# A change to a kernel

A Trainium2 kernel in raw Bass. Each change is traced through the code before it is run; then its result is given, and at the end why.

## The inputs

From the reference program:

~~~python
kernel_name = 'mk_macaron_d2_jaxref_r8_a08d59'
~~~

The reference program's inputs, by name, type and shape:

~~~text
L0_attn_x: float32 [8, 256, 256]
L0_attn_W_in: float32 [1024, 256]
L0_attn_conv_w: float32 [512, 4]
L0_attn_conv_b: float32 [512]
L0_attn_Wx: float32 [160, 512]
L0_attn_dt_ln_w: float32 [128]
L0_attn_b_ln_w: float32 [16]
L0_attn_c_ln_w: float32 [16]
L0_attn_Wdt: float32 [512, 128]
L0_attn_dt_bias: float32 [512]
L0_attn_A: float32 [512, 16]
L0_attn_D: float32 [512]
L0_attn_Wout: float32 [256, 512]
L0_ffn_gate_w: float32 [16, 256]
L0_ffn_w13: float32 [16, 352, 256]
L0_ffn_w2: float32 [16, 256, 176]
L0_ffn_sw13: float32 [704, 256]
L0_ffn_sw2: float32 [256, 352]
L1_attn_Wq: float32 [256, 256]
L1_attn_bq: float32 [256]
L1_attn_Wk: float32 [256, 256]
L1_attn_bk: float32 [256]
L1_attn_Wv: float32 [256, 256]
L1_attn_bv: float32 [256]
L1_attn_Wo: float32 [256, 256]
L1_attn_bo: float32 [256]
L1_ffn_SU_ug: float32 [256]
L1_ffn_SU_dp: float32 [1024]
L1_ffn_Wscale_ug: float32 [2048]
L1_ffn_Wscale_dp: float32 [256]
L1_ffn_W_up: float32 [1024, 256]
L1_ffn_W_gate: float32 [1024, 256]
L1_ffn_W_down: float32 [256, 1024]
~~~

## The kernel

This version passes the check below. Parts that the changes do not touch are left out, as marked.

~~~python
from contextlib import ExitStack
import numpy as np
import concourse.bass as bass
from concourse import mybir
F32 = mybir.dt.float32
F32R = mybir.dt.float32r
ALU = mybir.AluOpType
ACT = mybir.ActivationFunctionType
AX_X = mybir.AxisListType.X
P = 128
BATCH, SEQ, HID = 8, 256, 256
TOK = BATCH * SEQ
# ... lines 13 to 15 left out
KB = HID // P
# ... lines 17 to 24 left out
IN, NST, KCONV, RANK = 512, 16, 4, 128
IB = IN // P
XP = RANK + 2 * NST
HEADS, HD = 16, 16
MASKED = -1e30
class Sem:
    def __init__(self, k, name, per=0, credit=0, passes=0, total=0):
        self.per, self.key = per, k.kind + name
        key = self.key
        if key in k.used:
            self.sem, self.base = k.used[key]
        else:
            self.sem, self.base = k.ctx.enter_context(k.nc.semaphore(key)), credit
            if credit:
                k.credits.append(self)
        k.used[key] = self.sem, self.base + (total or passes * per)
    def at(self, count, it=0):
        v = it * self.per + (count + self.base)
        assert not isinstance(v, int) or v > 0, (self.key, count, it)
        return v
class Kern:
    def __init__(self, nc, ctx):
        self.nc, self.ctx, self.kind, self.credits, self.used = nc, ctx, "", [], {}
        self.base = 20480
        self.psum = ctx.enter_context(nc.psum_tensor("psum", [P, 8, 512], F32))
        self.X = self.keep("X", [P, TILES, HID])
# ... lines 51 to 57 left out
        self.xst = self.keep("x_stage", [P, 2, 2, HID])
# ... lines 59 to 62 left out
        self.half = self.keep("minus_half", [P, 16])
# ... lines 64 to 74 left out
        self.s_half = Sem(self, "half")
# ... lines 76 to 79 left out
    def at(self, name, shape, dt, off):
        return self.nc.alloc_sbuf_tensor_at(name, list(shape), dt, offset=off)
    def keep(self, name, shape, dt=F32):
        t = self.at(name, shape, dt, self.base)
        self.base += -(-4 * int(np.prod(shape[1:])) // 32) * 32
        return t
class Arena:
    def __init__(self, k, tag):
        self.k, self.tag, self.off = k, tag, k.arena
    def new(self, name, shape, dt=F32, over=None):
        off = self.off if over is None else over
        t = self.k.at(self.tag + name, shape, dt, off)
        end = off + -(-4 * int(np.prod(shape[1:])) // 32) * 32
# ... lines 93 to 96 left out
    at = tile * P
# ... lines 98 to 114 left out
class Tail:
# ... lines 116 to 118 left out
        self.two = False
# ... lines 120 to 152 left out
        c, self.two = NCH - 1, True
# ... lines 154 to 170 left out
        self.two = False
    def bank(self, p=1):
# ... lines 173 to 242 left out
        for kb in range(KB):
# ... lines 244 to 271 left out
    def choose(self, e, c, bank, part=None):
# ... lines 273 to 311 left out
    def store_gates(self, e, table, chunks=range(NCH)):
        for c in chunks:
            cols = slice(c * CHUNK, (c + 1) * CHUNK)
# ... lines 315 to 318 left out
    def sync(self, e):
# ... lines 320 to 323 left out
        for p in range(2):
            e.wait_ge(self.s_add.sem, self.s_add.at(p + 1, NCH - 1))
            rows = slice((TILES - 4 + 2 * p) * P, (TILES - 2 + 2 * p) * P)
# ... lines 327 to 329 left out
    def pool(self, e, c, slot):
        if slot in (0, 2) and not self.last:
# ... lines 332 to 336 left out
            if c < self.by_act:
                e.tensor_tensor(k.rs[:, p, :], k.rs[:, p, :], k.half[:, 0:2], ALU.pow).then_inc(self.s_pw.sem, 1)
# ... lines 339 to 342 left out
            else:
                e.tensor_tensor(k.rs[:, p, :], k.rs[:, p, :], k.half[:, 0:2], ALU.pow).then_inc(self.s_rs.sem, 1)
# ... lines 345 to 398 left out
class Glu:
    WCOLS = 2 * KB * P + HID
# ... lines 401 to 412 left out
    def __init__(self, k, tag, sizes, pack, gates, before, tail, handed=False):
# ... lines 414 to 417 left out
        self.tiles, G = sum(sizes), max(sizes)
        self.G = G
        self.before, self.tail = before, tail
# ... lines 421 to 493 left out
    def first(self, e, tiles=None):
# ... lines 495 to 501 left out
    def piece(self, e, j):
# ... lines 503 to 506 left out
        at, cols = i % self.PIECES, slice(c * CHUNK, (c + 1) * CHUNK)
# ... lines 508 to 543 left out
    def gu(self, e, j):
# ... lines 545 to 552 left out
        cols = slice(c * CHUNK, (c + 1) * CHUNK)
        for half in range(2):
            for kb in range(KB):
                w = slice((half * KB + kb) * P, (half * KB + kb + 1) * P)
                m = three(e, k.psum[:, b + half, :], self.wH[slot][:, w], self.wL[slot][:, w],
                          k.xH[:, kb, cols], k.xL[:, kb, cols], kb == 0, kb == KB - 1)
            m.then_inc((self.s_gu if half else self.s_gs).sem, 1)
    def down(self, e, j):
# ... lines 561 to 564 left out
        w, slot, end = slice(2 * KB * P, 2 * KB * P + HID), self.tile(j) % self.G, t == self.sizes[g] - 1
        for n in range(4):
            rows = slice(n * P, (n + 1) * P)
            m = three(e, self.sums(n // 2)[:, (n % 2) * HID:(n % 2 + 1) * HID], self.hH[:, j % 2, rows],
# ... lines 569 to 754 left out
        t, ps = self.tail, self.k.psum
# ... lines 756 to 779 left out
        t, ps = self.tail, self.k.psum
# ... lines 781 to 833 left out
class Reentry(Entry):
# ... lines 835 to 837 left out
    def pe(self, e, j):
# ... lines 839 to 843 left out
        if self.LOGITS.get(j) == 0:
# ... lines 845 to 851 left out
class Scan:
# ... lines 853 to 868 left out
    def __init__(self, k, tag, ins, before, tail, table):
        self.k, self.ins, self.before, self.tail, self.table = k, ins, before, tail, table
# ... lines 871 to 897 left out
        W = KB * 2 * IN
# ... lines 899 to 910 left out
        at = a.off
        self.raw = new("w_raw", [P, W])
        self.wL = new("w_lo", [P, W], F32R, over=at)
        self.wH = new("w_hi", [P, W], F32R)
        self.Wx, self.Wdt, self.Wout = new("Wx", [P, IB, XP]), new("Wdt", [P, IN]), new("Wout", [P, IB, HID])
        self.taps, self.Dd = new("taps", [P, IB, KCONV, P]), new("D_diag", [P, IB, P])
        self.hp = new("conv_in", [P, 2, 2, SEQ + KCONV - 1])
# ... lines 918 to 936 left out
    def unit(q):
        c, r = divmod(q, 2 * NST)
        return c, r // NST, r % NST
    def job(self, q):
        c, r = divmod(q, self.UNITS)
        name, ahead, *half = self.JOBS.get(r, (None, 0))
        if c == NCH - 1 and r in self.LAST:
            name, ahead, *half = self.LAST[r]
        if c == 0 and r in self.START:
            name, ahead, *half = self.START[r]
        part = half[0] if half else None
# ... lines 948 to 967 left out
    def sync(self, e):
        for q in range(self.N):
            c, h, n = self.unit(q)
# ... lines 971 to 984 left out
    def early(self, e):
        e.wait_ge(self.s_load.sem, 16 * self.LOADS)
        w, step = self.raw.shape[1] // 4, self.PACE
        for n in range(4):
            if n % 2 == 0:
                e.wait_ge(self.prev.s_hL.sem, self.prev.s_hL.at(step + 1))
                step += 1
            e.tensor_copy(self.wH[:, n * w:(n + 1) * w], self.raw[:, n * w:(n + 1) * w]).then_inc(self.s_wh.sem, 1)
        e.wait_ge(self.s_wh.sem, self.s_wh.at(4))
        for n in range(4):
            if n % 2 == 0:
                e.wait_ge(self.prev.s_hL.sem, self.prev.s_hL.at(step + 1))
                step += 1
            e.tensor_tensor(self.wL[:, n * w:(n + 1) * w], self.raw[:, n * w:(n + 1) * w],
                            self.wH[:, n * w:(n + 1) * w].bitcast(F32), ALU.subtract).then_inc(self.s_wl.sem, 1)
        e.memset(self.mean[0][:], 1.0 / RANK).then_inc(self.s_one.sem, 1)
        e.memset(self.eps[:], EPS).then_inc(self.s_one.sem, 1)
        e.memset(self.hp[:, :, :, 0:KCONV - 1], 0.0).then_inc(self.s_one.sem, 1)
        for m in range(IB):
            e.wait_ge(self.prev.s_hL.sem, self.prev.s_hL.at(step + 1))
            step += 1
            for tap in range(KCONV):
                e.tensor_scalar(self.taps[:, m, tap, :], self.k.ident[:], self.cw[:, m, tap:tap + 1], None,
                                ALU.mult).then_inc(self.s_diag.sem, 1)
        for m in range(IB):
            e.tensor_scalar(self.Dd[:, m, :], self.k.ident[:], self.D[:, m:m + 1], None,
                            ALU.mult).then_inc(self.s_diag.sem, 1)
    def pool(self, e):
        def inputs(q):
            c, h, n = self.unit(q)
# ... lines 1015 to 1059 left out
    def lost(self, e, c, h):
        b, m = 2 * c + h, slice(2 * h, 2 * h + 2)
# ... lines 1062 to 1064 left out
    def step(self, e, c, h):
        b, m = 2 * c + h, slice(2 * h, 2 * h + 2)
# ... lines 1067 to 1069 left out
    def times_u(self, e, c, h):
        b, m = 2 * c + h, slice(2 * h, 2 * h + 2)
# ... lines 1072 to 1080 left out
    def first_steps(self, e):
        m = slice(0, 2)
# ... lines 1083 to 1115 left out
    def tensor(self, e):
        k, ps = self.k, self.k.psum
        def project(c, m, bank):
            cols = slice(c * CHUNK, (c + 1) * CHUNK)
            self.before.ready(e, c)
            for kb in range(KB):
                w = slice(kb * 2 * IN + m * P, kb * 2 * IN + (m + 1) * P)
# ... lines 1123 to 1125 left out
        def conv(c, m, bank, part):
            e.wait_ge(self.s_hp.sem, self.s_hp.at(4 * c + m + 1))
            for tap in range(2 * part, 2 * part + 2):
                x = e.matmul(ps[:, bank, :].rearrange("p (s t) -> p s t", s=2), self.taps[:, m, tap, :],
                             self.hp[:, m % 2, :, tap:tap + SEQ], start=(tap == 0), stop=(tap == KCONV - 1))
# ... lines 1131 to 1148 left out
        def output(c, p, bank):
            e.wait_ge(self.s_yg.sem, self.s_yg.at(2 * c + 2))
            for j in range(2):
                rows = slice((2 * p + j) * P, (2 * p + j + 1) * P)
                for ib in range(IB):
                    x = e.matmul(ps[:, bank, j * HID:(j + 1) * HID], self.yg[:, ib, rows], self.Wout[:, ib, :],
# ... lines 1155 to 1205 left out
        def spread(q):
            c, h, n = self.unit(q)
# ... lines 1208 to 1214 left out
        for q in range(self.N):
            c, h, n = self.unit(q)
# ... lines 1217 to 1229 left out
            for m in self.DIAG.get(q % self.UNITS, ()):
# ... lines 1231 to 1234 left out
        for i, bank in enumerate(self.ENDS):
# ... lines 1236 to 1238 left out
    def scalar(self, e):
        k, ps = self.k, self.k.psum
# ... lines 1241 to 1243 left out
        def first_tap(i):
            e.wait_ge(self.s_hp.sem, self.s_hp.at(i + 1))
            e.activation(self.u(0, i).rearrange("p (s t) -> p s t", s=2), self.hp[:, i % 2, :, 0:SEQ], ACT.Copy,
# ... lines 1247 to 1321 left out
        def decays(q):
            c, h, n = self.unit(q)
# ... lines 1324 to 1342 left out
        for it, bank in ((("h0", 0), 0), (("h1", 0), 1), (("v0", 0), None), (("h2", 0), 2), (("v1", 0), None),
                         (("h3", 0), 3), (("v2", 0), None), (("v3", 0), None)):
# ... lines 1345 to 1376 left out
    def vector(self, e):
        k, ps = self.k, self.k.psum
        def convolve(i):
# ... lines 1380 to 1382 left out
            for tap in range(1, KCONV):
                x, w = self.hp[:, i % 2, :, tap:tap + SEQ], self.cw[:, i, tap:tap + 1]
# ... lines 1385 to 1394 left out
        def weigh(q):
            st = self.st[q % self.NBUF]
            e.wait_ge(self.s_scan.sem, self.s_scan.at(q + 1))
            e.wait_ge(self.s_C.sem, self.s_C.at(q + 1))
            e.tensor_tensor(st[:], st[:], ps[:, 6, :].unsqueeze(1).broadcast_to([P, 2, CHUNK]), ALU.mult).then_inc(self.s_z.sem, 1)
        def gate(c, h):
            b, m = 2 * c + h, slice(2 * h, 2 * h + 2)
            e.wait_ge(self.s_y.sem, self.s_y.at(NST * (b + 1)))
            e.wait_ge(self.s_sg.sem, self.s_sg.at(4 * c + 2 * h + 2))
            if c:
                e.wait_ge(self.s_o.sem, self.s_o.at(4 * c))
            e.tensor_tensor(self.yg[:, m, :], ps[:, 4:6, :], self.sg[:, m, :], ALU.mult).then_inc(self.s_yg.sem, 1)
        def add(c, p, bank=self.BANK):
            e.wait_ge(self.s_o.sem, self.s_o.at(4 * c + 2 * p + 2))
            x = k.X[:, 4 * c + 2 * p:4 * c + 2 * p + 2, :].rearrange("p j f -> p (j f)")
            e.tensor_tensor(x, x, ps[:, bank, :], ALU.add).then_inc(self.tail.s_add.sem, 1)
        def low(c, p):
            self.tail.home = ps[:, self.BANK, :]
            self.tail.low(e, c, p)
            self.tail.home = None
        tail = self.before
        self.prev.freed(e)
        e.wait_ge(self.s_load.sem, 16 * self.LOADS)
        e.tensor_copy(self.pick[:], self.eye[:])
        for b in range(2):
            e.tensor_copy(self.bc[64:P, b, :], self.eye[64:P, 0:1].broadcast_to([64, CHUNK]))
        for i in range(IB):
            convolve(i)
        for p in range(2):
            tail.stats(e, NCH - 1, p)
        for p in range(2):
            tail.norm(e, NCH - 1, p)
        self.normed(e, 0, 0)
        tail.both(e, NCH - 1, 0)
        self.normed(e, 0, 1)
        e.memset(ps[:, 0:4, :].rearrange("p b (s t) -> p (b s) t", s=2)[:, :, 0], 0.0).then_inc(self.s_zero.sem, 1)
        e.wait_ge(self.s_nm.sem, self.s_nm.at(2))
        e.tensor_copy(self.bc[0:2 * NST, 0, :], self.wt[1][:]).then_inc(self.s_bH.sem, 1)
        self.rows_lo(e, 0)
        tail.both(e, NCH - 1, 1)
        self.first_steps(e)
        e.wait_ge(self.s_b0.sem, self.s_b0.at(1))
        e.wait_ge(self.s_dtu.sem, self.s_dtu.at(1))
        e.tensor_tensor(self.st[0][:], self.dtu[:, 0:2, :], ps[:, self.BANK, :].unsqueeze(1).broadcast_to([P, 2, CHUNK]),
                        ALU.mult).then_inc(self.s_m.sem, 1)
        for q in range(self.N):
            c, r = divmod(q, self.UNITS)
            scan(q)
            if c and r in (4, 12):
                add(c - 1, 0 if r == 4 else 1)
            if c == NCH - 1 and r in (14, 20):
                low(0, r // 20)
            weigh(q)
            if q and r % NST == 0:
                gate((q - 1) // self.UNITS, 0 if r else 1)
            if c == NCH - 1 and r in (5, 12):
                self.tail.stats(e, 0, int(r == 12))
        gate(NCH - 1, 1)
        for p in range(2):
            self.tail.stats(e, 1, p)
        for p in range(2):
            add(NCH - 1, p, self.ENDS[p])
        if not self.next:
            self.tail.final(self.tail.dve, e)
class Attention:
    UNITS = 8
    N = NCH * UNITS
    ROWS = 3 * HD + 2
    PAIRS = HEADS // 2
    JOBS = {(0, 1): ("v1", 0), (1, 1): ("q0", 1), (2, 0): ("ln0", -1), (2, 1): ("k0", 1), (3, 1): ("out1", -1),
            (4, 1): ("q1", 1), (5, 1): ("k1", 1), (6, 0): ("ln1", -1), (6, 1): ("v0", 1), (7, 1): ("out0", 0)}
    BANK = 7
    def __init__(self, k, tag, ins, before, tail, rows, fixed):
        self.k, self.ins, self.before, self.tail = k, ins, before, tail
        self.rows, self.fixed = rows, fixed
        k.kind = tag
        self.s_load, self.s_wh, self.s_wl = Sem(k, "load"), Sem(k, "wh"), Sem(k, "wl")
        self.s_fix, self.s_kept, self.s_fill = Sem(k, "fix"), Sem(k, "kept"), Sem(k, "fill")
        self.s_one, self.s_bo = Sem(k, "one"), Sem(k, "bo")
        self.s_in, self.s_hi, self.s_lo = Sem(k, "in"), Sem(k, "hi"), Sem(k, "lo")
# ... lines 1475 to 1480 stand in the diff
        self.s_vp, self.s_v = Sem(k, "vp"), Sem(k, "v")
        self.s_oH, self.s_oL, self.s_out = Sem(k, "oH"), Sem(k, "oL"), Sem(k, "out")
        self.prior, last = {}, ("v1", 0)
        for c in range(NCH):
            for u in range(self.UNITS):
                for slot in range(2):
                    job = self.job(c, u, slot)
                    if job:
                        self.prior[job], last = last, job
        self.prior["out1", NCH - 1] = last
        a = Arena(k, tag)
        new = a.new
        self.pt = new("pT", [P, 2, 3, CHUNK])
        self.p0, self.p1 = new("p0", [P, 3, 4, P]), new("p1", [P, 3, 4, SEQ])
        self.v = new("v", [P, 4, self.PAIRS, 3 * HD])
        assert a.off <= k.arena + Glu.FFN_LOW
        a.off = k.arena + Glu.FFN_LOW
        self.st = [new(f"stack{i}", [P, KB, 4, CHUNK], F32R) for i in range(2)]
        W = KB * HID
        self.wH, self.wL = new("w_hi", [P, 4 * W], F32R), new("w_lo", [P, 4 * W], F32R)
        assert a.off <= Glu.early_at(k)
        a.off = Glu.ffn_raw_at(k)
        self.raw, self.mraw = new("w_raw", [P, 4 * W]), new("mask_raw", [P, P])
        assert a.off <= k.nc.sbuf_usable_end
        own = Arena(k, tag)
        own.off = k.gate_at
        new = own.new
        self.mask, self.one = new("mask", [P, P], F32R), new("ident_r", [P, P], F32R)
        self.bo = new("bo", [P, HID])
        self.bq, self.bk, self.bv = new("bq", [P, KB]), new("bk", [P, KB]), new("bv", [P, KB])
        self.bqs = new("bq_scaled", [P, KB])
        self.nm = new("neg_max", [P, 3, 8])
        self.sum, self.rec = new("p_sum", [P, 3, 8]), new("recip", [P, 3, 8])
        assert own.off <= k.gate_at + 4 * TOK
        acc = Arena(k, tag)
        acc.off = k.acc_at
        self.fix = [acc.new(n, [64, CHUNK], t) for n, t in (("fix", F32), ("fix_hi", F32R), ("fix_lo", F32R))]
        acc.off = k.acc_at
        self.oH, self.oL = acc.new("o_hi", [P, KB, CHUNK], F32R), acc.new("o_lo", [P, KB, CHUNK], F32R)
        self.stH, self.stL = acc.new("rows_hi", [P, 2, CHUNK], F32R), acc.new("rows_lo", [P, 2, CHUNK], F32R)
    LOADS = 10
    def job(self, c, u, slot):
        name, ahead = self.JOBS.get((u, slot), (None, 0))
        if not name or name == "v1" and c == 0 or name == "out1" and c == 0 or c + ahead >= NCH:
            return None
        return name, c + ahead
    @staticmethod
# ... lines 1528 to 1533 stand in the diff
    def read(self, e):
        e.wait_ge(self.s_pv.sem, self.s_pv.at(self.N))
    def freed(self, e):
        e.wait_ge(self.s_out.sem, self.s_out.at(2 * NCH))
    def norm_of(self, c):
        return (self.tail, c) if c >= 0 else (self.before, NCH - 1)
    def guest(self, part, e, c, slot):
        tail, c = self.norm_of(c)
        tail.home = self.k.psum[:, self.BANK, :]
        {"pe": tail.pe, "act": tail.act, "low": tail.low}[part](e, c, slot)
        tail.home = None
    def load(self, e):
        i = self.ins
        for n, w in enumerate(("Wq", "Wk", "Wv", "Wo")):
            e.dma_start(self.raw[:, n * KB * HID:(n + 1) * KB * HID], i[w]).then_inc(self.s_load.sem, 16)
        for dst, name in ((self.mraw, "mask"), (self.bq, "bq"), (self.bk, "bk"), (self.bv, "bv"), (self.fix[0], "fixed")):
            e.dma_start(dst[:], i[name]).then_inc(self.s_load.sem, 16)
        e.dma_start(self.bo[:], i["bo"].partition_broadcast(P)).then_inc(self.s_load.sem, 16)
    def sync(self, e):
        self.prev.prev.freed(e)
        e.wait_ge(self.prev.s_wH.sem, self.prev.s_wH.at(FFN_TILES))
        e.wait_ge(self.prev.s_wL.sem, self.prev.s_wL.at(FFN_TILES))
        self.load(e)
        e.wait_ge(self.s_fix.sem, self.s_fix.at(2))
        for i in range(2):
            e.dma_start(self.fixed[i], self.fix[1 + i][:].bitcast(F32)).then_inc(self.s_kept.sem, 16)
        e.wait_ge(self.s_kept.sem, self.s_kept.at(32))
        for kb in range(KB):
            for half in range(2):
                r = 64 * half + 3 * HD
                e.dma_start(self.st[0][r:r + 2, kb, :, :].bitcast(F32),
                            self.fixed[0][32:34, :].unsqueeze(1).broadcast_to([2, 4, CHUNK])
                            ).then_inc(self.s_fill.sem, 16)
                for i in range(2):
                    rows = self.fixed[i][8 * kb:8 * kb + 8, :].rearrange("(m two) t -> two m t", two=2)
                    e.dma_start(self.st[1][r + i:r + i + 1, kb, :, :].bitcast(F32),
                                rows[half:half + 1, :, :]).then_inc(self.s_fill.sem, 16)
        for c in range(NCH):
            for kb in range(KB):
                n = KB * c + kb
                for i in range(2):
                    e.wait_ge(self.s_lo.sem, self.s_lo.at(2 * n + i + 1))
                    for part, tile in enumerate((self.stH, self.stL)):
                        e.dma_start(self.rows[part, i, c, kb * P:(kb + 1) * P, :],
                                    tile[:, i, :].bitcast(F32)).then_inc(self.s_row[i].sem, 16)
                for i in range(2):
                    e.wait_ge(self.s_row[i].sem, self.s_row[i].at(32 * (n + 1)))
                    if c and i == 0:
                        e.wait_ge(self.s_S.sem, self.s_S.at(8 * (c - 1) + 4 * kb + 4))
                    for part, r in zip(((0, 1, 0), (0, 0, 1))[i], (0, HD, 2 * HD)):
                        src = self.rows[part, i, c, kb * P:(kb + 1) * P, :].rearrange("(m h d) t -> h d m t", h=2, d=HD)
                        for half in range(2):
                            at = 64 * half + r
                            e.dma_start(self.st[i][at:at + HD, kb, :, :].bitcast(F32), src[half]).then_inc(self.s_stack[i][kb].sem, 16)
        if self.tail.last:
            self.tail.sync(e)
    def pool(self, e):
        def bias(c):
            e.wait_ge(self.before.s_xs.sem, self.before.s_xs.at(2, c))
            x = self.k.X[:, 4 * c:4 * c + 4, :]
            e.tensor_tensor(x, x, self.bo[:].unsqueeze(1).broadcast_to([P, 4, HID]), ALU.add).then_inc(self.s_bo.sem, 1)
        def divide(n):
            e.wait_ge(self.s_rec.sem, self.s_rec.at(n + 1))
            r = n % 3
            for at, p, w in ((0, self.p0[:, r, :, :], P), (4, self.p1[:, r, :, :], SEQ)):
                m = e.tensor_tensor(p, p, self.rec[:, r, at:at + 4].unsqueeze(2).broadcast_to([P, 4, w]), ALU.mult)
            m.then_inc(self.s_p.sem, 1)
        e.wait_ge(self.s_load.sem, self.s_load.at(16 * self.LOADS))
        for c in range(NCH - 1):
            bias(c)
        self.prev.freed(e)
        e.memset(self.v[:], 0.0).then_inc(self.s_one.sem, 1)
        divide(0)
        for n in range(self.N):
            c, u = divmod(n, self.UNITS)
            if n + 1 < self.N:
                divide(n + 1)
            if u in (0, 4):
                tail, tc = self.norm_of(c - 1)
                tail.pool(e, tc, u // 2)
            if c == 0 and u == 6:
                bias(NCH - 1)
    def vacant(self, e, job):
        name, c = self.prior[job]
        n = int(name[-1])
        if name in ("q0", "k0", "q1", "k1"):
            e.wait_ge(self.s_lo.sem, self.s_lo.at(self.block(name, c) + 1))
        elif name in ("v0", "v1"):
            e.wait_ge(self.s_v.sem, self.s_v.at(2 * c + n + 1))
        elif name in ("out0", "out1"):
            e.wait_ge(self.tail.s_add.sem, self.tail.s_add.at(n + 1, c))
        else:
            tail, c = self.norm_of(c)
            e.wait_ge(tail.s_xL.sem, tail.s_xL.at(n + 1, c))
    @staticmethod
    def block(name, c):
        return 4 * c + ("q0", "k0", "q1", "k1").index(name)
    def project(self, e, name, c, bank):
        k, which, kb = self.k, "qk".index(name[0]), int(name[1])
        cols = slice(c * CHUNK, (c + 1) * CHUNK)
        self.before.ready(e, c)
        for b in range(KB):
            wH, wL = (w[:, kb * P:(kb + 1) * P] for w in self.weight(which, b))
            m = three(e, k.psum[:, bank, :], wH, wL, k.xH[:, b, cols], k.xL[:, b, cols], b == 0, b == KB - 1)
        m.then_inc(self.s_in.sem, 1)
    def beside_pe(self, e, j):
        if j == 15:
            e.wait_ge(self.s_wl.sem, self.s_wl.at(1))
            self.project(e, "q0", 0, 4)
        if j == 16:
            self.project(e, "k0", 0, 7)
        if j == 18:
            e.wait_ge(self.s_lo.sem, self.s_lo.at(2))
    def tensor(self, e):
        k, ps = self.k, self.k.psum
        def values(c, p, bank):
            self.before.ready(e, c)
            for j in range(2):
                cols = slice(c * CHUNK + (2 * p + j) * P, c * CHUNK + (2 * p + j + 1) * P)
                for b in range(KB):
                    m = three(e, ps[:, bank, j * HID:(j + 1) * HID], k.xH[:, b, cols], k.xL[:, b, cols],
                              *self.weight(2, b), j == 0 and b == 0, j == 1 and b == KB - 1)
            m.then_inc(self.s_vp.sem, 1)
        def output(c, p):
            e.wait_ge(self.s_oL.sem, self.s_oL.at(4 * c + p + 3))
            for j in range(2):
                cols = slice((2 * p + j) * P, (2 * p + j + 1) * P)
                for b in range(KB):
                    m = three(e, ps[:, self.BANK, j * HID:(j + 1) * HID], self.oH[:, b, cols], self.oL[:, b, cols],
                              *self.weight(3, b), j == 0 and b == 0, j == 1 and b == KB - 1)
            m.then_inc(self.s_out.sem, 1)
        def job(c, u, slot):
            it = self.job(c, u, slot)
            if not it:
                return
            self.vacant(e, it)
            name, c = it
            n = int(name[-1])
            if name[0] in "qk":
                self.project(e, name, c, self.BANK)
            elif name[0] == "v":
                values(c, n, self.BANK)
            elif name[0:3] == "out":
                output(c, n)
# ... lines 1678 to 1702 stand in the diff
            m.then_inc(self.s_S.sem, 1)
        def turn(n):
            e.wait_ge(self.s_p.sem, self.s_p.at(n + 1))
            for t in range(3):
                if n and t < 2:
                    e.wait_ge(self.s_pt01.sem, self.s_pt01.at(2 * n - 1 + t))
                elif n:
                    e.wait_ge(self.s_pt2.sem, self.s_pt2.at(n))
                for x in range(4):
                    if t == 2:
                        block = self.p1[:, n % 3, x, P:]
                    elif x % 2:
                        block = self.p1[:, n % 3, 2 * t + x // 2, 0:P]
                    else:
                        block = self.p0[:, n % 3, 2 * t + x // 2, :]
# ... lines 1718 to 1726 stand in the diff
                    if t == 0 and x % 2 == 0:
# ... lines 1728 to 1741 stand in the diff
        self.project(e, "q1", 0, 3)
        self.project(e, "k1", 0, 4)
        scores(1)
        self.prev.taken(e, NCH - 1)
        values(0, 0, 5)
        values(0, 1, self.BANK)
        for n in range(self.N):
            c, u = divmod(n, self.UNITS)
            if n + 2 < self.N:
                scores(n + 2)
            job(c, u, 0)
            if n == 0:
                e.wait_ge(self.s_lo.sem, self.s_lo.at(4))
                e.wait_ge(self.s_v.sem, self.s_v.at(1))
            turn(n)
            if n:
                weigh(n - 1)
            job(c, u, 1)
        weigh(self.N - 1)
        self.next.gu(e, 0)
        c = NCH - 1
        self.vacant(e, ("out1", c))
        output(c, 1)
    def beside_act(self, e, j):
        W = KB * HID
        if j == 12:
            e.wait_ge(self.s_load.sem, self.s_load.at(16 * self.LOADS))
            e.activation(self.wH[:, 0:W], self.raw[:, 0:W], ACT.Copy, scale=HD ** -0.5)
        if j == 13:
            e.activation(self.wH[:, W:], self.raw[:, W:], ACT.Copy).then_inc(self.s_wh.sem, 1)
        if j == 16:
            self.rows_hi(e, "q0", 0, 4)
        if j == 17:
            self.rows_hi(e, "k0", 0, 7)
    def beside_dve(self, e, j):
        W = KB * HID
        if j == 13:
            e.wait_ge(self.s_load.sem, self.s_load.at(16 * self.LOADS))
            e.tensor_scalar(self.bqs[:], self.bq[:], HD ** -0.5, None, ALU.mult)
            e.tensor_copy(self.mask[:], self.mraw[:])
            e.tensor_copy(self.one[:], self.k.ident[:])
            e.tensor_copy(self.fix[1][:], self.fix[0][:]).then_inc(self.s_fix.sem, 1)
            e.wait_ge(self.s_fix.sem, self.s_fix.at(1))
            e.tensor_tensor(self.fix[2][:], self.fix[0][:], self.fix[1][:].bitcast(F32),
                            ALU.subtract).then_inc(self.s_fix.sem, 1)
        if j == 14:
            e.wait_ge(self.s_wh.sem, self.s_wh.at(1))
            e.scalar_tensor_tensor(self.wL[:, 0:W], self.raw[:, 0:W], HD ** -0.5, self.wH[:, 0:W].bitcast(F32),
                                   ALU.mult, ALU.subtract)
            e.tensor_tensor(self.wL[:, W:], self.raw[:, W:], self.wH[:, W:].bitcast(F32),
                            ALU.subtract).then_inc(self.s_wl.sem, 1)
        if j == 16:
            self.rows_lo(e, "q0", 0, 4)
        if j == 17:
            self.rows_lo(e, "k0", 0, 7)
    def rows_hi(self, e, name, c, bank):
        n, i, kb = self.block(name, c), "qk".index(name[0]), int(name[1])
        e.wait_ge(self.s_in.sem, self.s_in.at(n + 1))
        if n >= 2:
            e.wait_ge(self.s_row[i].sem, self.s_row[i].at(32 * (n // 2)))
        bias = (self.bqs, self.bk)[i]
        e.activation(self.stH[:, i, :], self.k.psum[:, bank, :], ACT.Identity,
                     bias=bias[:, kb:kb + 1]).then_inc(self.s_hi.sem, 1)
    def rows_lo(self, e, name, c, bank):
        n, i, kb = self.block(name, c), "qk".index(name[0]), int(name[1])
        e.wait_ge(self.s_hi.sem, self.s_hi.at(n + 1))
        bias = (self.bqs, self.bk)[i]
        e.scalar_tensor_tensor(self.stL[:, i, :], self.k.psum[:, bank, :], bias[:, kb:kb + 1],
                               self.stH[:, i, :].bitcast(F32), ALU.add, ALU.subtract).then_inc(self.s_lo.sem, 1)
    def scalar(self, e):
        k, ps = self.k, self.k.psum
        def values_out(c, p, bank):
            e.wait_ge(self.s_vp.sem, self.s_vp.at(2 * c + p + 1))
            if c:
                e.wait_ge(self.s_pv.sem, self.s_pv.at(8 * c - 2 + 2 * p))
            else:
                e.wait_ge(self.s_one.sem, self.s_one.at(1))
            v = self.v[:, 2 * p:2 * p + 2, :, :].rearrange("p a m (z d) -> p (a m) z d", d=HD)[:, :, 0:3:2, :]
            e.activation(v, ps[:, bank, :].rearrange("p (a z d) -> p a z d", z=2, d=HD), ACT.Copy).then_inc(self.s_v.sem, 1)
        def out_hi(m):
            c, kb, b, _ = self.unit(2 * m + 1)
# ... lines 1823 to 1825 left out
            e.activation(self.oH[:, kb, b * SEQ:(b + 1) * SEQ], ps[:, 6, 0:SEQ], ACT.Identity,
                         bias=self.bv[:, kb:kb + 1]).then_inc(self.s_oH.sem, 1)
# ... lines 1828 to 1839 left out
        def exps(n, part):
# ... lines 1841 to 1851 left out
            for x in range(4):
                m = e.activation(self.p1[:, n % 3, x, :], ps[:, 1 + x // 2, x % 2 * SEQ:(x % 2 + 1) * SEQ], ACT.Exp,
                                 bias=self.nm[:, n % 3, 4 + x:5 + x], accum_out=self.sum[:, n % 3, 4 + x:5 + x])
            m.then_inc(self.s_exp.sem, 1)
# ... lines 1856 to 1888 left out
    def vector(self, e):
        k, ps = self.k, self.k.psum
        def out_lo(m):
            c, kb, b, _ = self.unit(2 * m + 1)
            e.wait_ge(self.s_oH.sem, self.s_oH.at(m + 1))
            at = slice(b * SEQ, (b + 1) * SEQ)
            e.scalar_tensor_tensor(self.oL[:, kb, at], ps[:, 6, 0:SEQ], self.bv[:, kb:kb + 1],
# ... lines 1896 to 1921 left out
        def recip(n):
            e.wait_ge(self.s_exp.sem, self.s_exp.at(n + 1))
# ... lines 1924 to 1966 left out
class Prep:
    NB = 2 * INTER // 512
    UP = HID ** -0.5
    DOWN = INTER ** -0.5
    def __init__(self, k, ins, pack, moe):
# ... lines 1972 to 1984 left out
        self.ug, self.dn = new("ug", [P, KB, 2 * INTER]), new("dn", [P, FFN_TILES, HID])
        self.had = new("had", [P, P])
        self.su, self.sd = new("su", [P, KB]), new("sd", [P, FFN_TILES])
        self.cu, self.cd = new("cu", [P, 2 * INTER]), new("cd", [P, HID])
        self.t1 = new("t1", [P, 2, 512])
        self.sum = new("sum", [P, KB, 512])
        self.d = [new("d", [P, FFN_TILES, HID]), self.dn]
# ... lines 1992 to 2048 left out
        for kb, op in enumerate((ALU.add, ALU.subtract)):
# ... lines 2050 to 2052 left out
        for kb in range(KB):
# ... lines 2054 to 2057 left out
    def pool(self, e):
        step = self.PACE
        e.wait_ge(self.s_ev.sem, self.s_ev.at(self.NB + 2))
        for stage, h in enumerate((1, 2, 4)):
# ... lines 2062 to 2066 left out
            for to, op in enumerate((ALU.add, ALU.subtract)):
                e.wait_ge(self.moe.s_hL.sem, self.moe.s_hL.at(step + 1))
                step += 1
                for x in range(2):
                    rows, cols = (slice(x * n, (x + 1) * n), slice(0, f)) if h < 4 else (slice(0, 1), slice(x * f, (x + 1) * f))
# ... lines 2072 to 2081 left out
        for t in range(0, FFN_TILES, 2):
# ... lines 2083 to 2085 left out
            e.tensor_tensor(self.d[1][:, t:t + 2, :], self.d[1][:, t:t + 2, :],
                            self.cd[:].unsqueeze(1).broadcast_to([P, 2, HID]), ALU.mult).then_inc(self.s_d.sem, 1)
def program(nc, ins, out, stages=6):
    with ExitStack() as ctx:
# ... lines 2090 to 2095 left out
        rows = nc.dram_tensor("attn_rows", [2, 2, NCH, HID, CHUNK], F32, kind="Internal").ap()
# ... lines 2097 to 2126 left out
        def _(e):
            for s in k.credits:
                e.sem_inc(s.sem, s.base)
            e.dma_start(k.ident[:], ins["ident"]).then_inc(k.s_const.sem, 16)
            entry.chunk(e, 0)
            e.dma_start(k.gw[:], ins["gate_w"]).then_inc(k.s_const.sem, 16)
            e.dma_start(k.fold[:], ins["add_parts"]).then_inc(k.s_const.sem, 16)
            moe.first(e, range(1))
            entry.chunk(e, 1)
            moe.first(e, range(1, 2))
            for c in range(2, NCH):
                entry.chunk(e, c)
            moe.first(e, range(2, MOE_G))
            prep.load(e)
            def meanwhile(e):
                prep.store(e)
                parts[1].load(e)
            moe.sync(e, meanwhile)
            for p in parts[1:]:
                p.sync(e)
        @block.gpsimd
        def _(e):
            e.memset(k.half[:], -0.5).then_inc(k.s_half.sem, 1)
            e.wait_ge(k.s_half.sem, k.s_half.at(1))
            entry.pool(e)
            prep.pool(e)
            parts[1].early(e)
            for p in parts:
                p.pool(e)
        @block.vector
        def _(e):
            entry.vector(e)
            e.wait_ge(k.s_const.sem, 48)
            e.tensor_copy(k.gwp[:, :, 0:NEXP], k.gw[:]).then_inc(k.s_init.sem, 1)
            e.wait_ge(k.s_init.sem, k.s_init.at(1))
            e.tensor_tensor(k.gwp[:, :, NEXP:], k.gw[:], k.gwp[:, :, 0:NEXP].bitcast(F32),
                            ALU.subtract).then_inc(k.s_init.sem, 1)
            for p in parts:
                p.vector(e)
        @block.scalar
        def _(e):
            for p in [entry] + parts:
                p.scalar(e)
        @block.tensor
        def _(e):
            e.wait_ge(k.s_const.sem, 48)
            for p in [entry] + parts:
                p.tensor(e)
def blocks(w, n=P):
    return w.reshape(-1, n, w.shape[-1]).transpose(1, 0, 2)
def layout(inputs):
    a = {n: np.asarray(v) for n, v in inputs.items()}
    f32 = np.float32
    out = {"x": a["L0_attn_x"], "ident": np.eye(P, dtype=f32)}
    out["add_parts"] = np.tile(np.eye(NEXP, dtype=f32), (2, 1))
    out["gate_w"] = blocks(a["L0_ffn_gate_w"].T)
    w13, sw13 = a["L0_ffn_w13"], a["L0_ffn_sw13"]
    full, own = MOE_TILES * P, 2 * EINT
    parts = []
    for half in range(2):
        w = np.zeros((full, HID), f32)
        w[:own] = sw13[half * own:(half + 1) * own]
        w[own:FEAT] = w13[:, half * EINT:(half + 1) * EINT, :].reshape(-1, HID)
        parts.append(w.reshape(MOE_TILES, P, KB, P).transpose(0, 3, 2, 1).reshape(MOE_TILES, P, KB * P))
    d = np.zeros((full, HID), f32)
    d[:own] = a["L0_ffn_sw2"].T
    d[own:FEAT] = a["L0_ffn_w2"].transpose(0, 2, 1).reshape(-1, HID)
    parts.append(d.reshape(MOE_TILES, P, HID))
    out["moe_pack"] = np.concatenate(parts, axis=2)
    out["ones"] = np.ones(CHUNK, f32)
    out["W_in"] = blocks(a["L0_attn_W_in"].T).reshape(P, -1)
    out["Wx"] = blocks(a["L0_attn_Wx"].T)
    out["Wdt"] = a["L0_attn_Wdt"].T
    out["Wout"] = blocks(a["L0_attn_Wout"].T)
    out["conv_w"] = blocks(a["L0_attn_conv_w"])
    for name in ("conv_b", "dt_bias", "D"):
        out[name] = a["L0_attn_" + name].reshape(-1, P).T
    out["A"] = blocks(a["L0_attn_A"])
    out["dt_ln"] = a["L0_attn_dt_ln_w"].reshape(P, 1)
    out["bc_ln"] = np.concatenate([a["L0_attn_b_ln_w"], a["L0_attn_c_ln_w"]]).reshape(2 * NST, 1)
# ... lines 2207 to 2216 stand in the diff
    fixed = np.zeros((64, CHUNK), f32)
    fixed[:HEADS] = np.tile(-slopes[:, None] * (SEQ - 1 - np.arange(SEQ, dtype=f32))[None, :], (1, 2))
    fixed[32:] = 1.0
    out["fixed"] = fixed
    out["mask"] = np.where(np.arange(P)[None, :] > np.arange(P)[:, None], MASKED, 0.0).astype(f32)
    had = np.ones((1, 1), f32)
    while had.shape[0] < P:
        had = np.block([[had, had], [had, -had]])
    out["had"] = had
    out["ffn_ug"] = blocks(np.concatenate([a["L1_ffn_W_gate"].T, a["L1_ffn_W_up"].T], axis=1))
    out["ffn_dn"] = blocks(a["L1_ffn_W_down"].T)
    out["su_ug"] = a["L1_ffn_SU_ug"].reshape(-1, P).T
    out["su_dp"] = a["L1_ffn_SU_dp"].reshape(-1, P).T
    out["c_ug"] = np.concatenate([a["L1_ffn_Wscale_ug"][INTER:], a["L1_ffn_Wscale_ug"][:INTER]])
    out["c_dp"] = a["L1_ffn_Wscale_dp"]
    return {n: np.ascontiguousarray(v, dtype=v.dtype) for n, v in out.items()}
def kernel(**inputs):
    import concourse.bacc as bacc
    from concourse.bass_utils import run_bass_kernel_spmd
    nc = bacc.Bacc("TRN2", target_bir_lowering=False, num_devices=1)
    arrays = layout(inputs)
    ins = {n: nc.dram_tensor(n, list(v.shape), mybir.dt.from_np(v.dtype), kind="ExternalInput").ap()
           for n, v in arrays.items()}
    out = nc.dram_tensor("out", [BATCH, SEQ, HID], F32, kind="ExternalOutput").ap()
    program(nc, ins, out)
    return run_bass_kernel_spmd(nc, [arrays], core_ids=[0]).results[0]["out"]
~~~

## The check

Each version is built for the chip and then run in the instruction-level simulator with its race detector on. The run must end, and the outputs must be finite and agree with the reference within bounds. A version can fail by a data race, a semaphore race, a deadlock, NaN or inf, wrong values, a read of memory that it has not written, or a refusal by the build. The simulator fills memory that was never written with NaN and refuses most reads of bytes that still belong to an earlier tile. The race detector takes semaphore waits and drains, with what follows from them, as order. Queue order serves between TensorE's matmuls and transposes, except in the row-tile case below; on another engine it does not order a compute instruction's write after an earlier compute instruction's read, whatever the distance. It also counts as data races, when nothing orders them, two engines on one PSUM bank and 32-partition quadrant, reads included; two matmuls from different row tiles of one tiling mode into one bank and quadrant; and two Pool instructions in which different Q7 cores both read or both write the same 16 partitions, the cores being counted from each operand's start partition. A wait on an engine's compute instruction covers its earlier compute instructions. Most reads of SBUF or PSUM bytes last written under another tensor's name are refused, padding included.

## Change 1, to the kernel above

~~~diff
--- before.py
+++ after.py
@@ -1475,6 +1475,7 @@
         self.s_row = [Sem(k, f"row{i}") for i in range(2)]
         self.s_stack = [[Sem(k, f"stack{i}_{kb}") for kb in range(KB)] for i in range(2)]
         self.s_SA, self.s_S, self.s_nA, self.s_nB = Sem(k, "SA"), Sem(k, "S"), Sem(k, "nA"), Sem(k, "nB")
+        self.s_left = Sem(k, "left")
         self.s_eA, self.s_exp, self.s_rec = Sem(k, "eA"), Sem(k, "exp"), Sem(k, "rec")
         self.s_p, self.s_T = Sem(k, "p"), Sem(k, "T")
         self.s_pt01, self.s_pt2, self.s_pv = Sem(k, "pt01"), Sem(k, "pt2"), Sem(k, "pv")
@@ -1528,6 +1529,9 @@
     def unit(n):
         c, u = divmod(n, 8)
         return c, u // 4, u // 2 % 2, u % 2
+    def head(self, y, g):
+        half, x = y // 2, 2 * g + y % 2
+        return slice(64 * half, 64 * half + self.ROWS), x
     def weight(self, which, kb):
         at = (which * KB + kb) * HID
         return self.wH[:, at:at + HID], self.wL[:, at:at + HID]
@@ -1678,25 +1682,34 @@
             else:
                 self.guest("pe", e, c, 2 * n + 1)
         def scores(n):
-            c, kb, b, half = self.unit(n)
-            r = slice(64 * half, 64 * half + self.ROWS)
+            c, kb, b, g = self.unit(n)
             if n % 4 == 0:
                 for i in range(2):
                     e.wait_ge(self.s_stack[i][kb].sem, self.s_stack[i][kb].at(96 * (c + 1)))
             if n:
                 e.wait_ge(self.s_eA.sem, self.s_eA.at(n))
+                e.wait_ge(self.s_exp.sem, self.s_exp.at(n))
             q, kk = self.st
-            for x in range(4):
-                e.matmul(ps[:, 0, x * P:(x + 1) * P], q[r, kb, x, b * SEQ:b * SEQ + P],
-                         kk[r, kb, x, b * SEQ:b * SEQ + P], start=(x == 0), stop=False)
+            def early(y):
+                r, x = self.head(y, g)
+                return e.matmul(ps[:, 0, y * P:(y + 1) * P], q[r, kb, x, b * SEQ:b * SEQ + P],
+                                kk[r, kb, x, b * SEQ:b * SEQ + P], start=(y == 0), stop=False)
+            def late(y):
+                r, x = self.head(y, g)
+                e.matmul(ps[:, 1 + y // 2, y % 2 * SEQ:(y % 2 + 1) * SEQ], q[r, kb, x, b * SEQ + P:(b + 1) * SEQ],
+                         kk[r, kb, x, b * SEQ:(b + 1) * SEQ], start=(y % 2 == 0), stop=False)
+            early(0)
+            late(2)
+            early(1).then_inc(self.s_left.sem, 1)
+            late(3)
+            late(0)
+            e.wait_ge(self.s_left.sem, self.s_left.at(n + 1))
+            early(2)
+            late(1)
+            early(3)
             m = e.matmul(ps[:, 0, :].rearrange("p (x t) -> p x t", x=4), self.one[:],
                          self.mask[:].unsqueeze(1).broadcast_to([P, 4, P]), start=False, stop=True)
             m.then_inc(self.s_SA.sem, 1)
-            if n:
-                e.wait_ge(self.s_exp.sem, self.s_exp.at(n))
-            for x in range(4):
-                e.matmul(ps[:, 1 + x // 2, x % 2 * SEQ:(x % 2 + 1) * SEQ], q[r, kb, x, b * SEQ + P:(b + 1) * SEQ],
-                         kk[r, kb, x, b * SEQ:(b + 1) * SEQ], start=(x % 2 == 0), stop=False)
             for y in range(2):
                 m = e.matmul(ps[:, 1 + y, :].rearrange("p (x t) -> p x t", x=2)[:, :, P:], self.one[:],
                              self.mask[:].unsqueeze(1).broadcast_to([P, 2, P]), start=False, stop=True)
@@ -1718,9 +1731,9 @@
                     m = e.transpose(ps[:, 3 + t, x * P:(x + 1) * P], block, k.ident[:])
                 m.then_inc(self.s_T.sem, 1)
         def weigh(n):
-            c, kb, b, half = self.unit(n)
+            c, kb, b, g = self.unit(n)
             e.wait_ge(self.s_v.sem, self.s_v.at(2 * c + b + 1))
-            if n > 1 and half == 0:
+            if n > 1 and g == 0:
                 e.wait_ge(self.s_oL.sem, self.s_oL.at(n // 2))
             for t in range(2):
                 for x in range(4):
@@ -1728,14 +1741,14 @@
                         e.wait_ge(self.s_pt01.sem, self.s_pt01.at(2 * n + x // 2 + 1))
                     elif x == 0:
                         e.wait_ge(self.s_pt2.sem, self.s_pt2.at(n + 1))
-                    v = self.v[:, 2 * b + t, 4 * kb + x, half * HD:(half + 2) * HD]
+                    v = self.v[:, 2 * b + t, 4 * kb + x, g * HD:(g + 2) * HD]
                     at = 32 * x
                     if t == 0:
                         m = e.matmul(ps[at:at + 32, 6, 0:SEQ], v, self.pt[:, n % 2, x // 2, x % 2 * SEQ:(x % 2 + 1) * SEQ],
-                                     start=(half == 0), stop=False)
+                                     start=(g == 0), stop=False)
                     else:
                         m = e.matmul(ps[at:at + 32, 6, P:SEQ], v, self.pt[:, n % 2, 2, x * P:(x + 1) * P],
-                                     start=False, stop=(half == 1))
+                                     start=False, stop=(g == 1))
             m.then_inc(self.s_pv.sem, 1)
         e.wait_ge(self.s_fill.sem, self.s_fill.at(16 * 6 * KB))
         scores(0)
@@ -2207,10 +2220,12 @@
     out["mean_bc"] = np.kron(np.eye(2, dtype=f32), np.full((NST, NST), 1.0 / NST, f32))
     out["state_pick"] = np.zeros((P, 2 * NST), f32)
     out["state_pick"][:4 * NST] = np.tile(np.eye(2 * NST, dtype=f32), (2, 1))
+    order = np.arange(HID).reshape(KB, 2, 2, 2, HD).transpose(0, 3, 2, 1, 4).reshape(-1)
+    heads = {"Wv": a["L1_attn_Wv"][:, order], "Wo": a["L1_attn_Wo"][order], "bv": a["L1_attn_bv"][order]}
     for name in "qkvo":
-        out["W" + name] = blocks(a["L1_attn_W" + name]).reshape(P, -1)
+        out["W" + name] = blocks(heads.get("W" + name, a["L1_attn_W" + name])).reshape(P, -1)
     for name in "qkv":
-        out["b" + name] = a["L1_attn_b" + name].reshape(-1, P).T
+        out["b" + name] = heads.get("b" + name, a["L1_attn_b" + name]).reshape(-1, P).T
     out["bo"] = a["L1_attn_bo"]
     first = 2.0 ** (-2.0 ** -(np.log2(HEADS) - 3))
     slopes = np.array([first * first ** i for i in range(HEADS)], dtype=f32)
~~~

### Trace

1. The hunks in order.
- `Attention.__init__`: new semaphore `s_left`.
- New method `head(y, g)`: gives a partition slice (0:50 or 64:114, as `ROWS` is 3*16+2 = 50) and a column block x.
- `scores`: the wait on `s_exp` moves ahead of all matmuls. The eight score matmuls on banks 0, 1 and 2 are reordered and mix both partition halves. `s_left` gets one increment and one wait per unit.
- `weigh`: `half` becomes `g`, for the slice of `self.v` and for the start and stop flags on bank 6.
- `layout`: columns of Wv, rows of Wo, and bv are permuted by `order`.

2. `head` and Python scope. `@staticmethod` sits above `unit` only, so `head` is an ordinary method and `self.head(y, g)` binds. For g = 0 it gives y0 (0:50, x 0), y1 (0:50, x 1), y2 (64:114, x 0), y3 (64:114, x 1). For g = 1, x becomes 2 and 3. All are below 4, the third dimension of `st`. Start partitions stay 0 and 64. `early` returns the matmul, so `early(1).then_inc` has an object; `late` returns nothing and nobody uses its result.

3. Which head does each (y, g) compute? The stack is filled from `"(m h d) t -> h d m t"` with h = 2, so half h, block m is head 2m + h inside kb. Then (y, g) is head 2*(2g + y%2) + y//2 = 4g + 2(y%2) + y//2. Unit g = 0 does heads 0, 2, 1, 3, and g = 1 does 4, 6, 5, 7. Each of the eight occurs once. The fixed rows arrive with `"(m two) t -> two m t"`, the same head 2m + half, so the slope rows stay beside the right K rows.

4. Does V match? `values_out` puts column (pair*2 + z)*16 + d of the projection into pair `pair`, slot 0 or slot 2 of three. `weigh` reads pair 4*kb + x, with x meaning y: g = 0 takes columns 0:32 (z = 0, then zeros), g = 1 takes 16:48 (zeros, then z = 1). The V column needed for (kb, y, g) is therefore kb*128 + y*32 + g*16 + d. `order` reshapes to (kb, a, b, c, d), where head = 4a + 2b + c, and transposes to (kb, c, b, a, d): position kb*128 + c*64 + b*32 + a*16 + d. With y = 2c + b and g = a, the head there is 4g + 2(y%2) + y//2, equal to step 3. Example: y = 2, g = 1 is position 80, c = 1, b = 0, a = 1, head 5; the scores give 4 + 0 + 1 = 5. It agrees.

5. Output side. Bank 6 rows for y are 32y to 32y + 31, g in each upper or lower 16, so `oH[:, kb, :]` holds position kb*128 + 32y + 16g + d. `output` contracts it with `weight(3, b)`, rows b*128 onward of Wo, which is `Wo[order]`. `bv[order]`, reshaped (-1, P).T, sits at the same position. Wv is used as the moving operand with rows as input, so permuting its columns permutes outputs. Softmax buffers, sums and maxima are indexed by y throughout the printed lines (`p0`, `p1`, `nm`, `sum`, `rec`), so they follow.

6. Row tiles. K = 50 at partitions 0 and 64 are different row tiles of one mode. The Trainium skill's PSUM page says different row tiles may not access one bank at the same time and that software must order them. Bank 0 takes early(0), early(1) from partition 0 and early(2), early(3) from partition 64. Is that ordered? `early(1).then_inc(self.s_left.sem, 1)` precedes `e.wait_ge(self.s_left.sem, self.s_left.at(n + 1))`, which precedes early(2) and early(3). The wait covers early(0) too. Closed.

7. Banks 1 and 2. `1 + y // 2` sends late(0), late(1) to bank 1, both from partition 0, and late(2), late(3) to bank 2, both from partition 64. No bank mixes tiles here. The row tiles that overlap in the new order, early(0) with late(2) or late(3) with late(0), use different banks. The mask matmul takes all 128 rows, a different tiling mode from the two halves.

8. Across units. early(0) of unit n, on partition 0, follows early(3) of n−1, on partition 64, in bank 0. `s_eA.at(n)` is met after the exponentials of n−1 read bank 0, and `s_exp.at(n)` after those of banks 1 and 2. The reads follow the mask matmul's `s_SA` and `s_S` through the maxima; the lines of that chain are largely left out. For n = 0 neither wait existed before, for any of the three banks, and the new order touches no other bank.

9. Flags. early(0) has start and M = 128, so it clears bank 0 in all quadrants; early(1) to early(3) find clear bits in their own 128 columns and overwrite. In bank 2, late(2) (start) is issued before late(3). In bank 1, late(0) (start) is issued before late(1). Masks then add with start False. Had late(1) preceded late(0), late(1) would have lost its bits; the order does not do that.

10. `s_left` values. One increment per unit, n = 0: 1, n = 15: 16, n = 31: 32; waits 1, 16, 32. `at(count)` with per 0 is count + base. The next increment is issued after the wait that consumed the last. The waiting instruction is behind its own incrementer on the queue, so it cannot starve. No other printed line in this class uses the name. The total of semaphores cannot be formed from the printed lines.

11. The moved wait: can it cycle? Unit n + 2 now needs `s_exp` at n + 2, that is all exponentials of n + 1, before it issues `s_SA` for n + 2. Formerly `s_SA` came before that wait. A cycle would need the second-part maxima or exponentials of n + 1 to sit behind the first-part maxima of n + 2 on Vector or Scalar. The Vector and Scalar loops are left out, so their order is not visible. The second part of n + 1 depends on `s_S` of n + 1, issued a whole unit earlier, so a unit-by-unit order closes it. Nothing after `s_SA` of n + 2 on TensorE is needed, since the same `s_exp` wait already stood before the late matmuls.

12. Overwriting the stacks. Sync waits `s_S.at(8 * (c - 1) + 4 * kb + 4)` before refilling kb. Units 4kb to 4kb + 3 of chunk c−1 are the readers, whichever half they use, and `s_S` still sits on each unit's last mask matmul. The first read waits on `at(96 * (c + 1))` when n % 4 == 0, which counts both halves (3 parts × 2 halves × 16 = 96), so reading both halves in the first unit is covered.

13. Weighing. The head permutation, the bank flags and the operand shapes all close. The riskiest new access is early(2) into bank 0 from the other row tile, closed by the wait on `s_left.at(n + 1)`. What remains is the unseen order of Vector and Scalar around the earlier `s_exp` wait, where a deadlock is possible but no printed line shows it. The forecast is that the change passes.

Verdict before the run: it passes the check (chance of passing: 84 in 100).

### Result

The version passed the check.

## Why change 1 passed

A near version failed with a data race:

~~~text
PsumBankConflict: PSUM bank conflict (core 0): PE WRITE(psum) and the earlier PE WRITE(psum) both use PSUM bank 0, partitions 0-31, and nothing orders them: the earlier instruction is PE instruction #6604 and engine PE is only synchronized with PE instructions through #6577. PSUM collision: two Tensor Engine matmuls from different row tiles (stationary operands at SBUF partitions 0 and 64, tiling mode 64x128) write the same PSUM bank quadrant (partitions 0-127 and 0-127) without ordering. The PE array runs different row tiles of one tiling mode concurrently; on trn2 this is NRT error 1004 (PSUM_COLLISION) at 4 or more fp32 columns per matmul and silently wrong sums at 1-2 columns.
[cut]
~~~

From that version to this one:

~~~diff
--- before.py
+++ after.py
@@ -1476,4 +1476,5 @@
         self.s_stack = [[Sem(k, f"stack{i}_{kb}") for kb in range(KB)] for i in range(2)]
         self.s_SA, self.s_S, self.s_nA, self.s_nB = Sem(k, "SA"), Sem(k, "S"), Sem(k, "nA"), Sem(k, "nB")
+        self.s_left = Sem(k, "left")
         self.s_eA, self.s_exp, self.s_rec = Sem(k, "eA"), Sem(k, "exp"), Sem(k, "rec")
         self.s_p, self.s_T = Sem(k, "p"), Sem(k, "T")
@@ -1690,11 +1691,21 @@
                 e.wait_ge(self.s_exp.sem, self.s_exp.at(n))
             q, kk = self.st
-            for y, z in ((0, 2), (1, 3), (2, 0), (3, 1)):
+            def early(y):
                 r, x = self.head(y, g)
-                e.matmul(ps[:, 0, y * P:(y + 1) * P], q[r, kb, x, b * SEQ:b * SEQ + P],
-                         kk[r, kb, x, b * SEQ:b * SEQ + P], start=(y == 0), stop=False)
-                r, x = self.head(z, g)
-                e.matmul(ps[:, 1 + z // 2, z % 2 * SEQ:(z % 2 + 1) * SEQ], q[r, kb, x, b * SEQ + P:(b + 1) * SEQ],
-                         kk[r, kb, x, b * SEQ:(b + 1) * SEQ], start=(z % 2 == 0), stop=False)
+                return e.matmul(ps[:, 0, y * P:(y + 1) * P], q[r, kb, x, b * SEQ:b * SEQ + P],
+                                kk[r, kb, x, b * SEQ:b * SEQ + P], start=(y == 0), stop=False)
+            def late(y):
+                r, x = self.head(y, g)
+                e.matmul(ps[:, 1 + y // 2, y % 2 * SEQ:(y % 2 + 1) * SEQ], q[r, kb, x, b * SEQ + P:(b + 1) * SEQ],
+                         kk[r, kb, x, b * SEQ:(b + 1) * SEQ], start=(y % 2 == 0), stop=False)
+            early(0)
+            late(2)
+            early(1).then_inc(self.s_left.sem, 1)
+            late(3)
+            late(0)
+            e.wait_ge(self.s_left.sem, self.s_left.at(n + 1))
+            early(2)
+            late(1)
+            early(3)
             m = e.matmul(ps[:, 0, :].rearrange("p (x t) -> p x t", x=4), self.one[:],
                          self.mask[:].unsqueeze(1).broadcast_to([P, 4, P]), start=False, stop=True)
~~~

The change interleaves the two row tiles, stationary operands at partitions 0 and 64, so that neighbouring matmuls can run side by side. Bank 0 is the place where this could break: `early(0)` and `early(1)` write it from partition 0, `early(2)` and `early(3)` from partition 64. What keeps it right is `early(1).then_inc(self.s_left.sem, 1)`, met by `e.wait_ge(self.s_left.sem, self.s_left.at(n + 1))` before `early(2)`. A wait on `early(1)` also covers `early(0)`.

The near version ran the loop `((0, 2), (1, 3), (2, 0), (3, 1))` with no wait in it. Its message names bank 0, starts 0 and 64, and PE synchronized only through #6577 when #6604 was the earlier writer. The pair is likely the y = 2 early matmul against the y = 0 or y = 1 one. The deciding rule is in the message, the check and the PSUM page: queue order does not cover different row tiles of one tiling mode on one bank and quadrant.

Banks 1 and 2 need no such wait within a unit, since late(0) and late(1) both come from partition 0, late(2) and late(3) both from 64. In the kernel before the change one unit used a single half; across units the `s_eA` and `s_exp` waits stood between the halves.

The trace in hindsight. The forecast was right, and step 6 decided it: it found the two row tiles in bank 0 and closed them with the `s_left` wait, the place where the near version raced. Step 7 correctly cleared banks 1 and 2. The recounts hold: 50 rows, head 5 at position 80, 96 per stack, and waits running to 32. Steps 8 and 11 rested partly on left-out Vector and Scalar lines; the pass settles for this check the doubt of a deadlock from the earlier `s_exp` wait, and that of the head permutation in steps 3 to 5. A run on a chip: not run.

To carry over. When matmuls from different row tiles of one tiling mode are interleaved on TensorE, list the bank, quadrant and start partition of each write, and for every bank and quadrant that both tiles reach look for a wait or an explicit drain between them, because queue order does not serve there.
